# A change to a kernel

A Trainium2 kernel in Tile for eight cores. Each change is traced through the code before it is run; then its result is given, and at the end why.

## The inputs

From the reference program:

~~~python
kernel_name = 'mk_conv_preact_d1_conv_nchw64_01a86f'
~~~

The reference program's inputs, by name, type and shape, before any split over the cores:

~~~text
x: bfloat16 [2048, 64, 16, 16]
L0_conv_w_up: bfloat16 [64, 64, 4, 4]
L0_conv_b_up: bfloat16 [64]
L0_conv_w_left: bfloat16 [64, 64, 4, 4]
L0_conv_b_left: bfloat16 [64]
L0_conv_w_right: bfloat16 [64, 64, 4, 4]
L0_conv_b_right: bfloat16 [64]
~~~

## The kernel

This version passes the check below.

~~~python
import numpy as np
import concourse.bass as bass
from concourse import mybir
from concourse.libnrt import PhysicalAddress, logical_to_physical_core_id, get_dma_mask_from_physical
F32 = mybir.dt.float32
BF16 = mybir.dt.bfloat16
ACT = mybir.ActivationFunctionType
OP = mybir.AluOpType
ET = mybir.EngineType
N_ARMS = 128
ROUNDS = [2, 4, 5] + [8] * 16
OWN = 8
SLOTS = 4
STREAMS = 3
PF = 4
XBUFS = 5
PER = sum(ROUNDS)
PER0 = sum(ROUNDS[:OWN])
assert 7 * PER + PER0 == 1024
TAPS = {
    "up": [(0, 0), (0, 1), (1, 1), (2, 1), (2, 2)],
    "left": [(1, 1), (2, 0), (2, 1), (2, 2), (3, 1)],
    "right": [(1, 1), (2, 1), (2, 2), (2, 3), (3, 3)],
}
CONVS = ["up", "left", "right"]
ORG = {"up": (0, 0), "left": (1, 0), "right": (1, 1)}
ADDS = {
    "up": [(2, 0, 3, 2, 1, 6), (3, 0, 2, 2, 1, 6), (1, 1, 2, 6, 3, 3)],
    "left": [(2, 0, 2, 2, 1, 6), (3, 1, 2, 2, 1, 6), (1, 1, 2, 5, 2, 4), (0, 1, 2, 7, 4, 2)],
    "right": [(2, 0, 2, 2, 1, 6), (3, 0, 2, 2, 1, 6), (1, 0, 2, 5, 3, 4), (0, 1, 2, 7, 3, 2), (4, 7, 1, 0, 0, 1)],
}
WRAPS = [
    (6 * 18 + 0, 6 * 18 + 12, 37, 4),
    (6 * 18 + 13, 6 * 18 + 1, 37, 4),
    (7 * 18 + 13, 7 * 18 + 1, 74, 2),
    (1 * 18 + 5, 13 * 18 + 5, 20, 4),
    (1 * 18 + 3, 13 * 18 + 15, 17, 4),
    (14 * 18 + 16, 2 * 18 + 4, 17, 4),
    (14 * 18 + 5, 2 * 18 + 5, 20, 4),
    (4 * 18 + 10, 16 * 18 + 10, 1, 1),
    (14 * 18 + 6, 2 * 18 + 6, 1, 1),
    (4 * 18 + 1, 16 * 18 + 13, 1, 1),
    (14 * 18 + 15, 2 * 18 + 3, 1, 1),
]
def input_shard_spec():
    return {}
def view(ap, off, dims):
    return bass.AP(ap.tensor, ap.offset + off, [ap.ap[0], *dims])
class Arm:
    def __init__(self, arm):
        self.rank = arm.logical % 8
        base = arm.logical - self.rank
        phys = [logical_to_physical_core_id(base + q, arm.node_id_4) for q in range(8)]
        masks = [get_dma_mask_from_physical(phys[q], phys[0]) for q in range(8)]
        root = PhysicalAddress.from_phys(phys[0], node_id=arm.node_id_4)
        self.to_root = dict(pid=root.pnc, routing_id=root.rid, dma_engine_mask=masks[self.rank])
        self.incs = [bin(m).count("1") for m in masks]
def kernel(tc, ins, outs):
    nc = tc.nc
    x, out = ins["x"], outs[0]
    xv = x[:, :, :, :].rearrange("(j b) c h w -> (b c) j (h w)", b=2)
    ov = out[:, :, :, :].rearrange("(j b) c h w -> (b c) j (h w)", b=2)
    import ml_dtypes
    eye = nc.inline_tensor(np.eye(64, dtype=ml_dtypes.bfloat16), name="eye")
    R = len(ROUNDS)
    offs = [sum(ROUNDS[:k]) for k in range(R)]
    def at(r, k):
        o = (PER0 + (r - 1) * PER if r else 0) + offs[k]
        return slice(o, o + ROUNDS[k])
    with (
        tc.sbuf_pool(name="const", bufs=1) as cp,
        tc.sbuf_pool(name="xp", bufs=1) as xp,
        tc.sbuf_pool(name="recv", bufs=SLOTS) as rp,
        tc.sbuf_pool(name="small", bufs=4) as sp,
        tc.psum_pool(name="ps", bufs=2) as pp,
        tc.psum_pool(name="pst", bufs=1) as pt,
    ):
        scratch = rp.tile([128, 7, 2048], BF16, name="recv")
        wsb = scratch[0:64, :3, :]
        bsb = cp.tile([1, 3, 2, 64], BF16, name="bsb")
        eyesb = cp.tile([64, 64], BF16, name="eyesb")
        wl = cp.tile([128, 3, 5, 128], BF16, name="wl")
        ones = cp.tile([1, 512], BF16, name="ones")
        warm = cp.tile([1, 1], F32, name="warm")
        ys = [cp.tile([128, 8, 18, 18], BF16, name=f"y{i}") for i in range(3)]
        xbuf = [xp.tile([128, 8, 256], BF16, name=f"xt{i}") for i in range(XBUFS)]
        small = ROUNDS.index(8)
        xts = [cp.tile([128, P, 256], BF16, name=f"xs{P}") for P in ROUNDS[:small]]
        xts += [xbuf[i % XBUFS] for i in range(R - small)]
        def load_w(eng, v):
            wd = ins["L0_conv_w_" + CONVS[v]][:, :, :, :].rearrange("o c h w -> o (c h w)")
            eng.dma_start(
                out=wsb[:, v].rearrange("o (b f) -> o b f", b=2),
                in_=bass.AP(wd.tensor, wd.offset, [wd.ap[0], [0, 2], wd.ap[1]]),
            )
        with tc.manual_schedule(engines={ET.SP, ET.Activation}):
            nc.scalar.dma_start(out=eyesb[:], in_=eye[:])
            load_w(nc.scalar, 0)
            for arm in tc.SwitchCoreId([ET.SP], n=N_ARMS):
                nc.sync.dma_start(out=xts[0][:], in_=xv[:, at(arm.logical % 8, 0)])
            load_w(nc.sync, 1)
            load_w(nc.sync, 2)
            for arm in tc.SwitchCoreId([ET.SP], n=N_ARMS):
                r = arm.logical % 8
                for k in range(1, PF if r else OWN):
                    nc.sync.dma_start(out=xts[k][:], in_=xv[:, at(r, k)])
        for v, n in enumerate(CONVS):
            bd = ins["L0_conv_b_" + n][:]
            nc.gpsimd.dma_start(out=bsb[:, v], in_=bass.AP(bd.tensor, bd.offset, [[0, 1], [0, 2], bd.ap[0]]))
        nc.vector.memset(ones[:], 1.0)
        nc.vector.memset(warm[:], 1.0)
        nc.scalar.activation(out=warm[:], in_=warm[:], func=ACT.Sqrt)
        nc.vector.memset(wl[0:64, :, :, 64:128], 0.0)
        nc.vector.memset(wl[64:128, :, :, 0:64], 0.0)
        for i, y in enumerate(ys):
            eng = nc.vector if i == 0 else nc.gpsimd
            eng.memset(view(y[:], 0, [[324, 8], [17 * 18, 2], [1, 18]]), 0.0)
            eng.memset(view(y[:], 0, [[324, 8], [18, 18], [17, 2]]), 0.0)
        def weights(v):
            wps = pp.tile([128, 5, 64], BF16, name="wps", tag=f"cv{v}")
            for t, (a, b) in enumerate(TAPS[CONVS[v]]):
                src = view(wsb, v * 2048 + a * 4 + b, [[16, 128]])
                nc.tensor.transpose(wps[:, t], src, eyesb[:])
            for p in (0, 64):
                half = (slice(p, p + 64), v, slice(None), slice(p, p + 64))
                if v == 1:
                    nc.scalar.copy(wl[half], wps[p : p + 64])
                else:
                    nc.vector.tensor_copy(wl[half], wps[p : p + 64])
        def stats(k):
            P, xt = ROUNDS[k], xts[k]
            st = sp.tile([128, 8, 6], F32, name="st")
            for j in range(P):
                nc.vector.bn_stats(out=st[:, j], in_=xt[:, j])
            sq = sp.tile([128, 8, 2], F32, name="sq")
            mean2 = view(st[:], 1, [[6, P], [3, 2]])
            m2 = view(st[:], 2, [[6, P], [3, 2]])
            nc.vector.tensor_tensor(out=sq[:, :P], in0=mean2, in1=mean2, op=OP.mult)
            nc.vector.scalar_tensor_tensor(out=m2, in0=m2, scalar=1.0 / 128, in1=sq[:, :P], op0=OP.mult, op1=OP.add)
            hs = sp.tile([128, 8, 2], F32, name="hs")
            tot = sp.tile([128, 8, 2], F32, name="tot")
            nc.vector.tensor_tensor(out=hs[:, :P], in0=st[:, :P, 1:3], in1=st[:, :P, 4:6], op=OP.add)
            nc.vector.stream_shuffle(out=sq[:, :P], in_=hs[:, :P], mask=[i ^ 1 for i in range(32)])
            nc.vector.tensor_tensor(out=tot[:, :P], in0=hs[:, :P], in1=sq[:, :P], op=OP.add)
            var = sp.tile([128, 8], F32, name="var")
            rstd = sp.tile([128, 8], F32, name="rstd")
            nmr = sp.tile([128, 8], F32, name="nmr")
            s1, s2 = tot[:, :P, 0], tot[:, :P, 1]
            nc.vector.scalar_tensor_tensor(out=var[:, :P], in0=s1, scalar=-1.0 / 16, in1=s1, op0=OP.mult, op1=OP.mult)
            nc.vector.scalar_tensor_tensor(out=var[:, :P], in0=s2, scalar=0.25, in1=var[:, :P], op0=OP.mult, op1=OP.add)
            nc.vector.tensor_scalar(out=var[:, :P], in0=var[:, :P], scalar1=0.0, scalar2=1e-5, op0=OP.max, op1=OP.add)
            nc.scalar.activation(out=var[:, :P], in_=var[:, :P], func=ACT.Sqrt)
            nc.vector.reciprocal(rstd[:, :P], var[:, :P])
            nc.vector.scalar_tensor_tensor(
                out=nmr[:, :P], in0=s1, scalar=-0.25, in1=rstd[:, :P], op0=OP.mult, op1=OP.mult
            )
            return rstd, nmr
        def normalize(k, rstd, nmr):
            P, xt, y = ROUNDS[k], xts[k], ys[k % 3]
            for j in range(P):
                nc.scalar.activation(
                    out=y[:, j, 1:17, 1:17],
                    in_=xt[:, j].rearrange("p (h w) -> p h w", h=16),
                    func=ACT.Identity,
                    bias=nmr[:, j : j + 1],
                    scale=rstd[:, j : j + 1],
                )
            for i, (d, s, step, n) in enumerate(WRAPS):
                copy = nc.vector.tensor_copy if k == 0 and i % 2 else nc.scalar.copy
                copy(view(y[:], d, [[324, P], [step, n]]), view(y[:], s, [[324, P], [step, n]]))
        def convs(k):
            P, xt, y = ROUNDS[k], xts[k], ys[k % 3]
            pss = []
            for v, n in enumerate(CONVS):
                ps = pp.tile([128, 8, 8, 8], F32, name="cps", tag=f"cv{v}")
                pss.append(ps)
                nc.tensor.matmul(
                    ps[:, :P], bsb[:, v].rearrange("a b o -> a (b o)"), ones[:, : P * 64], start=True, stop=False
                )
                for t, (a, b) in enumerate(TAPS[n]):
                    rhs = view(y[:], a * 18 + b, [[324, P], [36, 8], [2, 8]])
                    nc.tensor.matmul(ps[:, :P], wl[:, v, t], rhs, start=False, stop=t == 4)
            return pss
        def adds(k, pss):
            P, xt = ROUNDS[k], xts[k]
            for ps, n in zip(pss, CONVS):
                r0, c0 = ORG[n]
                for i, j, rows, di, dj, w in ADDS[n]:
                    pin = view(ps[:], i * 8 + j, [[64, P], [di * 8 + dj, rows], [1, w]])
                    xio = view(
                        xt[:], (2 * i + r0) * 16 + 2 * j + c0, [[256, P], [di * 32 + dj * 2, rows], [2, w]]
                    )
                    nc.vector.tensor_tensor(out=xio, in0=xio, in1=pin, op=OP.add)
        def exchange(k):
            P, xt, f = ROUNDS[k], xts[k], k + PF
            recv = rp.tile([128, 7, 2048], BF16, name="recv")
            with tc.collective(
                replica_groups=[list(range(8))],
                shared_outs=[recv[:]],
                sems=2,
                alternate_barrier_sems=True,
                stream=f"s{k % STREAMS}",
            ) as cc:
                for arm in tc.SwitchCoreId([ET.Pool, ET.SP], n=N_ARMS):
                    me = Arm(arm)
                    r = me.rank
                    if r:
                        send = cc.remote_dma(
                            recv[:, r - 1, : P * 256],
                            xt[:, :P].rearrange("p j f -> p (j f)"),
                            remote_sem=cc.sems[r // 4],
                            **me.to_root,
                        )
                        if f < R:
                            with tc.issue_after(send.ins):
                                nc.gpsimd.dma_start(out=xts[f][:, : ROUNDS[f]], in_=xv[:, at(r, f)])
                    else:
                        cc.wait_entry_barrier(synchronizes=[recv[:]])
                        cc.wait_inc(cc.sems[0], sum(me.incs[1:4]), acquire=[recv[:, :3]])
                        cc.wait_inc(cc.sems[1], sum(me.incs[4:]), acquire=[recv[:, 3:]])
                        if k < OWN:
                            nc.sync.dma_start(out=ov[:, at(0, k)], in_=xt[:, :P])
                        for q in range(1, 8):
                            nc.sync.dma_start(
                                out=ov[:, at(q, k)],
                                in_=recv[:, q - 1, : P * 256].rearrange("p (j f) -> p j f", f=256),
                            )
        with tc.manual_schedule(engines={ET.PE, ET.DVE, ET.Activation}):
            warmup = pt.tile([128, 512], F32, name="warmup")
            for _ in range(9):
                nc.tensor.matmul(warmup[:], ones[:, :128], ones[:], start=True, stop=True)
            weights(1)
            norm = stats(0)
            weights(0)
            weights(2)
            normalize(0, *norm)
            for k in range(R):
                pss = convs(k)
                if k + 1 < R:
                    normalize(k + 1, *stats(k + 1))
                adds(k, pss)
                exchange(k)
~~~

## The check

Each version is built for the chip and then run in the instruction-level simulator with its race detector on. The run must end, and the outputs must be finite and agree with the reference within bounds. A version can fail by a data race, a semaphore race, a deadlock, NaN or inf, wrong values, a read of memory that it has not written, or a refusal by the build. The simulator fills memory that was never written with NaN and refuses most reads of bytes that still belong to an earlier tile. Tile gives a tile its slot at its first write; tiles of one tag take their slots in the order in which the code first writes them, while other ready work may be reordered; a deadlock over slots is found when the kernel is built.

## Change 1, to the kernel above

~~~diff
--- before.py
+++ after.py
@@ -8,12 +8,13 @@
 OP = mybir.AluOpType
 ET = mybir.EngineType
 N_ARMS = 128
-ROUNDS = [2, 4, 5] + [8] * 16
-OWN = 8
+ROUNDS = [2, 3, 4, 5, 7] + [8] * 15
+OWN = 7
+SMALL = 5
 SLOTS = 4
 STREAMS = 3
-PF = 4
-XBUFS = 5
+PF = 5
+XBUFS = 7
 PER = sum(ROUNDS)
 PER0 = sum(ROUNDS[:OWN])
 assert 7 * PER + PER0 == 1024
@@ -84,9 +85,8 @@
         warm = cp.tile([1, 1], F32, name="warm")
         ys = [cp.tile([128, 8, 18, 18], BF16, name=f"y{i}") for i in range(3)]
         xbuf = [xp.tile([128, 8, 256], BF16, name=f"xt{i}") for i in range(XBUFS)]
-        small = ROUNDS.index(8)
-        xts = [cp.tile([128, P, 256], BF16, name=f"xs{P}") for P in ROUNDS[:small]]
-        xts += [xbuf[i % XBUFS] for i in range(R - small)]
+        xts = [cp.tile([128, P, 256], BF16, name=f"xs{P}") for P in ROUNDS[:SMALL]]
+        xts += [xbuf[i % XBUFS] for i in range(R - SMALL)]
         def load_w(eng, v):
             wd = ins["L0_conv_w_" + CONVS[v]][:, :, :, :].rearrange("o c h w -> o (c h w)")
             eng.dma_start(
@@ -107,15 +107,20 @@
         for v, n in enumerate(CONVS):
             bd = ins["L0_conv_b_" + n][:]
             nc.gpsimd.dma_start(out=bsb[:, v], in_=bass.AP(bd.tensor, bd.offset, [[0, 1], [0, 2], bd.ap[0]]))
-        nc.vector.memset(ones[:], 1.0)
-        nc.vector.memset(warm[:], 1.0)
-        nc.scalar.activation(out=warm[:], in_=warm[:], func=ACT.Sqrt)
-        nc.vector.memset(wl[0:64, :, :, 64:128], 0.0)
-        nc.vector.memset(wl[64:128, :, :, 0:64], 0.0)
-        for i, y in enumerate(ys):
-            eng = nc.vector if i == 0 else nc.gpsimd
-            eng.memset(view(y[:], 0, [[324, 8], [17 * 18, 2], [1, 18]]), 0.0)
-            eng.memset(view(y[:], 0, [[324, 8], [18, 18], [17, 2]]), 0.0)
+        for y, j in [(ys[1], 0), (ys[2], 0), (ys[0], 2)]:
+            nc.gpsimd.memset(view(y[:], j * 324, [[324, 8 - j], [17 * 18, 2], [1, 18]]), 0.0)
+            nc.gpsimd.memset(view(y[:], j * 324, [[324, 8 - j], [18, 18], [17, 2]]), 0.0)
+        def prepare():
+            nc.vector.memset(ones[:], 1.0)
+            nc.vector.memset(warm[:], 1.0)
+            nc.scalar.activation(out=warm[:], in_=warm[:], func=ACT.Sqrt)
+            nc.vector.memset(view(ys[0][:], 0, [[324, 2], [17 * 18, 2], [1, 18]]), 0.0)
+            nc.vector.memset(wl[0:64, :, :, 64:128], 0.0)
+            nc.vector.memset(view(ys[0][:], 0, [[324, 2], [18, 18], [17, 2]]), 0.0)
+            nc.vector.memset(wl[64:128, :, :, 0:64], 0.0)
+        def warmup(n):
+            for _ in range(n):
+                nc.tensor.matmul(heat[:], ones[:, :128], ones[:], start=True, stop=True)
         def weights(v):
             wps = pp.tile([128, 5, 64], BF16, name="wps", tag=f"cv{v}")
             for t, (a, b) in enumerate(TAPS[CONVS[v]]):
@@ -130,31 +135,42 @@
         def stats(k):
             P, xt = ROUNDS[k], xts[k]
             st = sp.tile([128, 8, 6], F32, name="st")
-            for j in range(P):
-                nc.vector.bn_stats(out=st[:, j], in_=xt[:, j])
+            return st, [lambda j=j: nc.vector.bn_stats(out=st[:, j], in_=xt[:, j]) for j in range(P)]
+        def moments(k, st):
+            P = ROUNDS[k]
             sq = sp.tile([128, 8, 2], F32, name="sq")
-            mean2 = view(st[:], 1, [[6, P], [3, 2]])
-            m2 = view(st[:], 2, [[6, P], [3, 2]])
-            nc.vector.tensor_tensor(out=sq[:, :P], in0=mean2, in1=mean2, op=OP.mult)
-            nc.vector.scalar_tensor_tensor(out=m2, in0=m2, scalar=1.0 / 128, in1=sq[:, :P], op0=OP.mult, op1=OP.add)
             hs = sp.tile([128, 8, 2], F32, name="hs")
             tot = sp.tile([128, 8, 2], F32, name="tot")
-            nc.vector.tensor_tensor(out=hs[:, :P], in0=st[:, :P, 1:3], in1=st[:, :P, 4:6], op=OP.add)
-            nc.vector.stream_shuffle(out=sq[:, :P], in_=hs[:, :P], mask=[i ^ 1 for i in range(32)])
-            nc.vector.tensor_tensor(out=tot[:, :P], in0=hs[:, :P], in1=sq[:, :P], op=OP.add)
             var = sp.tile([128, 8], F32, name="var")
             rstd = sp.tile([128, 8], F32, name="rstd")
             nmr = sp.tile([128, 8], F32, name="nmr")
+            mean2 = view(st[:], 1, [[6, P], [3, 2]])
+            m2 = view(st[:], 2, [[6, P], [3, 2]])
             s1, s2 = tot[:, :P, 0], tot[:, :P, 1]
-            nc.vector.scalar_tensor_tensor(out=var[:, :P], in0=s1, scalar=-1.0 / 16, in1=s1, op0=OP.mult, op1=OP.mult)
-            nc.vector.scalar_tensor_tensor(out=var[:, :P], in0=s2, scalar=0.25, in1=var[:, :P], op0=OP.mult, op1=OP.add)
-            nc.vector.tensor_scalar(out=var[:, :P], in0=var[:, :P], scalar1=0.0, scalar2=1e-5, op0=OP.max, op1=OP.add)
-            nc.scalar.activation(out=var[:, :P], in_=var[:, :P], func=ACT.Sqrt)
-            nc.vector.reciprocal(rstd[:, :P], var[:, :P])
-            nc.vector.scalar_tensor_tensor(
-                out=nmr[:, :P], in0=s1, scalar=-0.25, in1=rstd[:, :P], op0=OP.mult, op1=OP.mult
-            )
-            return rstd, nmr
+            sq, hs, tot, var, rstd, nmr = sq[:, :P], hs[:, :P], tot[:, :P], var[:, :P], rstd[:, :P], nmr[:, :P]
+            stt = nc.vector.scalar_tensor_tensor
+            swap = [i ^ 1 for i in range(32)]
+            def root():
+                nc.vector.tensor_scalar(out=var, in0=var, scalar1=0.0, scalar2=1e-5, op0=OP.max, op1=OP.add)
+                nc.scalar.activation(out=var, in_=var, func=ACT.Sqrt)
+            return (rstd, nmr), [
+                lambda: nc.vector.tensor_tensor(out=sq, in0=mean2, in1=mean2, op=OP.mult),
+                lambda: stt(out=m2, in0=m2, scalar=1.0 / 128, in1=sq, op0=OP.mult, op1=OP.add),
+                lambda: nc.vector.tensor_tensor(out=hs, in0=st[:, :P, 1:3], in1=st[:, :P, 4:6], op=OP.add),
+                lambda: nc.vector.stream_shuffle(out=sq, in_=hs, mask=swap),
+                lambda: nc.vector.tensor_tensor(out=tot, in0=hs, in1=sq, op=OP.add),
+                lambda: stt(out=var, in0=s1, scalar=-1.0 / 16, in1=s1, op0=OP.mult, op1=OP.mult),
+                lambda: stt(out=var, in0=s2, scalar=0.25, in1=var, op0=OP.mult, op1=OP.add),
+                root,
+                lambda: None,
+                lambda: nc.vector.reciprocal(rstd, var),
+                lambda: stt(out=nmr, in0=s1, scalar=-0.25, in1=rstd, op0=OP.mult, op1=OP.mult),
+            ]
+        def weave(one, two):
+            for i in range(max(len(one), len(two))):
+                for steps in (one, two):
+                    if i < len(steps):
+                        steps[i]()
         def normalize(k, rstd, nmr):
             P, xt, y = ROUNDS[k], xts[k], ys[k % 3]
             for j in range(P):
@@ -183,6 +199,7 @@
             return pss
         def adds(k, pss):
             P, xt = ROUNDS[k], xts[k]
+            steps = []
             for ps, n in zip(pss, CONVS):
                 r0, c0 = ORG[n]
                 for i, j, rows, di, dj, w in ADDS[n]:
@@ -190,7 +207,10 @@
                     xio = view(
                         xt[:], (2 * i + r0) * 16 + 2 * j + c0, [[256, P], [di * 32 + dj * 2, rows], [2, w]]
                     )
-                    nc.vector.tensor_tensor(out=xio, in0=xio, in1=pin, op=OP.add)
+                    steps.append(
+                        lambda xio=xio, pin=pin: nc.vector.tensor_tensor(out=xio, in0=xio, in1=pin, op=OP.add)
+                    )
+            return steps
         def exchange(k):
             P, xt, f = ROUNDS[k], xts[k], k + PF
             recv = rp.tile([128, 7, 2048], BF16, name="recv")
@@ -215,6 +235,8 @@
                             with tc.issue_after(send.ins):
                                 nc.gpsimd.dma_start(out=xts[f][:, : ROUNDS[f]], in_=xv[:, at(r, f)])
                     else:
+                        if OWN <= f < SMALL + XBUFS:
+                            nc.gpsimd.memset(xts[f][:], 0.0)
                         cc.wait_entry_barrier(synchronizes=[recv[:]])
                         cc.wait_inc(cc.sems[0], sum(me.incs[1:4]), acquire=[recv[:, :3]])
                         cc.wait_inc(cc.sems[1], sum(me.incs[4:]), acquire=[recv[:, 3:]])
@@ -225,18 +247,33 @@
                                 out=ov[:, at(q, k)],
                                 in_=recv[:, q - 1, : P * 256].rearrange("p (j f) -> p j f", f=256),
                             )
+        heat = pt.tile([128, 512], F32, name="heat")
         with tc.manual_schedule(engines={ET.PE, ET.DVE, ET.Activation}):
-            warmup = pt.tile([128, 512], F32, name="warmup")
-            for _ in range(9):
-                nc.tensor.matmul(warmup[:], ones[:, :128], ones[:], start=True, stop=True)
-            weights(1)
-            norm = stats(0)
-            weights(0)
-            weights(2)
+            prepare()
+            warmup(8)
+            st, steps = stats(0)
+            weave(steps, [])
+            norm, steps = moments(0, st)
+            weave(steps, [])
+            for v in (1, 0, 2):
+                weights(v)
+                warmup(1)
             normalize(0, *norm)
+            warmup(3)
+            st, steps = stats(1)
+            weave(steps, [])
             for k in range(R):
-                pss = convs(k)
+                add = adds(k, convs(k))
                 if k + 1 < R:
-                    normalize(k + 1, *stats(k + 1))
-                adds(k, pss)
+                    norm, steps = moments(k + 1, st)
+                    st, more = stats(k + 2) if k + 2 < R else (None, [])
+                    if k == 0:
+                        weave(steps, add)
+                        weave(more, [])
+                    else:
+                        weave(steps, more)
+                        weave(add, [])
+                    normalize(k + 1, *norm)
+                else:
+                    weave(add, [])
                 exchange(k)
~~~

### Trace

1. Diff, in order.
   - Constants: `ROUNDS = [2, 3, 4, 5, 7] + [8] * 15`, `OWN = 7`, `SMALL = 5`, `PF = 5`, `XBUFS = 7`.
   - `xts`: five small tiles, then `xbuf[i % 7]`.
   - Border memsets of `ys` are split between GpSimd and a new `prepare()` on VectorE; `ones`, `warm` and the `wl` zeros move into it.
   - `warmup(n)` writes `heat`.
   - `stats` returns closures; new `moments`, `weave`; `adds` returns closures.
   - `exchange`: a GpSimd memset of `xts[f]` in the rank 0 arm.
   - Main loop: statistics run two rounds ahead, woven with moments after k = 0.

2. Counts. PER = 21 + 120 = 141, PER0 = 21 + 16 = 37, and 7·141 + 37 = 1024, so the assertion holds. R = 20. Rank 0 owns 0..36; rank r starts at 37 + (r−1)·141; rank 7 ends at 883 + 141 = 1024. Every image is covered once. `SMALL` equals `ROUNDS.index(8)`. The largest matmul is 8·64 = 512 fp32 columns, one bank; P = 7 gives 448.

3. Space, per partition: recv 4·7·4096 = 114688; ys 15552; small x tiles 21·512 = 10752; xbuf 7·4096 = 28672; constants about 5800; small pool 4·480 = 1920. That is about 177400 bytes against roughly 208 KiB usable. PSUM: three `cv` tags with two banks each plus `heat` is seven of eight banks.

4. Which bytes does rank 0 read in rounds it does not own? It loads `range(1, OWN)`, that is xts[1..6], plus xts[0]. xts[5] and xts[6] are xbuf0 and xbuf1, so xbuf2..6 (xts[7..11]) get no load there. The new guard `if OWN <= f < SMALL + XBUFS` is 7 ≤ f < 12, hit at k = 2..6, and each memset writes the whole `xts[f][:]`. The first reader of xts[7] is `stats(7)`, emitted in trip k = 5; its memset is emitted in `exchange(2)`. For xts[11], memset at k = 6, read at k = 9. xts[12] is xbuf0, holding rank 0's round 5. All seven buffers are written before being read.

5. Do the zeros give inf? var is clamped with `OP.max` to 0 and gets 1e-5 added, so rstd is about 316 and nmr is 0. y is 0 and the convolution gives the bias; later reuses normalize finite numbers. These rounds are never stored, since `if k < OWN` guards the store. The memset is legal on GpSimd: SBUF, bf16, all 128 partitions. The Pool arm exists because of `[ET.Pool, ET.SP]`. The consumer on VectorE depends on it through the same tile, with Tile tracking the write; that the writer differs by arm (Pool compute against DMA) is the new element. How the switch joins its arms is not printed, but DMA loads of the same tile occur there in only some arms already.

6. Other ranks' loads. Initially xts[0..4]. `exchange(0)` loads f = 5, `exchange(7)` loads f = 12 into xbuf0, whose last users are round 5's statistics, normalize, adds and send, all emitted two trips earlier. `exchange(14)` loads f = 19; k = 15 gives 20, stopped by `if f < R`. Reader side: `stats(k+2)` in trip k reads a load from `exchange(k-3)`; stats(5) in trip 3 uses the load of trip 0. Emitted in the right order every time.

7. Could that lookahead close a cycle? VectorE in trip k waits for load k+2, queued behind send k−3, which needs `adds(k-3)`, earlier on VectorE. The send also needs rank 0's entry barrier, hence a free recv slot there, which needs older stores on SP and the older sends. None of these needs trip k. Rank 0's own memsets wait for no older reader, as xbuf2..6 are fresh. No cycle.

8. Weaving. `moments` has eleven steps, including `lambda: None`; their own order is the old order. The names `sq, hs, tot, ...` are rebound to slices after `s1, s2` and before any closure runs, so the closures see the slices; `mean2` and `m2` view the `st` passed in. In `root`, VectorE writes var, ScalarE takes the square root, then `reciprocal` reads it: Tile adds those waits. The Trainium skill says the DRAIN does not make a same-engine read-after-write safe, so back-to-back dependents need a semaphore; none is written by hand here, and Tile generates them from the accesses.

9. k = 0: `weave(steps, add)` mixes 11 moment steps with 3 + 4 + 5 = 12 adds. Adds touch xts[0] and PSUM; moments touch round 1's small tiles. Then `more` = stats(2) on xts[2]. Disjoint. k = 8: moments(9) with eight bn_stats of xts[10] = xbuf5, while adds(8) writes xts[8] = xbuf3. k = 18: `st, more = None, []`, moments(19) use the old `st` because the call precedes the rebinding. k = 19: only adds. The closures bind `j=j`, `xio=xio, pin=pin`, so no late-binding fault arises.

10. Small slots: each tag gets one tile per round with 4 bufs. `st` of round k+2 is written while k+1's is read: two live. rstd and nmr of k+1 are read by `normalize(k+1)` in the same trip. Enough.

11. Borders. ys[0] images 0 and 1 on VectorE with counts 2; images 2..7 on GpSimd with offset 2·324 and count 6, ending at 2592 elements. Round 0 has P = 2, so VectorE's half covers it; round 3 (P = 5) uses ys[0] too and meets the GpSimd half through tracked dependencies. ys[1] and ys[2] are complete.

12. Start-up. `prepare()` writes `ones` before `warmup(8)`. `wl` zero blocks and copied blocks are disjoint. `heat` has its own bank, no other engine reads it, and its `start=True` clears bits in that bank only; the Trainium skill confines the zero region to the bank holding the output. ScalarE order is warm root, root(0), weights(1) copy, normalize(0): each waits only for earlier work. VectorE's stats(1) waits on an initial SP load. No cycle through the manual orders.

13. PSUM rotation: wps takes one slot of each tag, cps(0) the other, cps(1) waits for the wps copies, cps(2) for adds(0). convs(2) comes after adds(0) in program order.

14. Forecast: no fault found. The riskiest access is rank 0's reading of xts[7..11], closed by `nc.gpsimd.memset(xts[f][:], 0.0)` under its exact range; the remaining doubt is the join of arms that write one tile by different engines. A pass is expected.

Verdict before the run: it passes the check (chance of passing: 85 in 100).

### Result

The version passed the check.

## Why change 1 passed

A near version read memory that it had not written, or went out of bounds:

~~~text
concourse.bass_interp.WorkerFailure: Worker process crashed during simulation: 1 (exit code 1), 2 (exit code 1), 3 (exit code 1), 4 (exit code 1), 5 (exit code 1), 6 (exit code 1), 7 (exit code 1), 8 (exit code 1)
Worker 1 raised RuntimeError: Attempt to read data for sbuf tensor y0_118 (id: 12) accessed memory that's partially uninitialized
(The other workers' errors are in this exception's `raised`, and on stderr.)
~~~

From that version to this one:

~~~diff
--- before.py
+++ after.py
@@ -108,7 +108,7 @@
             bd = ins["L0_conv_b_" + n][:]
             nc.gpsimd.dma_start(out=bsb[:, v], in_=bass.AP(bd.tensor, bd.offset, [[0, 1], [0, 2], bd.ap[0]]))
-        for y in ys[1:]:
-            nc.gpsimd.memset(view(y[:], 0, [[324, 8], [17 * 18, 2], [1, 18]]), 0.0)
-            nc.gpsimd.memset(view(y[:], 0, [[324, 8], [18, 18], [17, 2]]), 0.0)
+        for y, j in [(ys[1], 0), (ys[2], 0), (ys[0], 2)]:
+            nc.gpsimd.memset(view(y[:], j * 324, [[324, 8 - j], [17 * 18, 2], [1, 18]]), 0.0)
+            nc.gpsimd.memset(view(y[:], j * 324, [[324, 8 - j], [18, 18], [17, 2]]), 0.0)
         def prepare():
             nc.vector.memset(ones[:], 1.0)
~~~

The easiest place to break was the zero border of `ys[0]`. The old code cleared the borders of all eight images of `y0` on VectorE. The change leaves VectorE, in `prepare()`, only a `[324, 2]` pattern: images 0 and 1, enough for round 0 with P = 2. `ys[0]` is used again in round 3, where P = 5, and from round 6 on with 8 images. `normalize` writes the interior `1:17, 1:17`, and `WRAPS` copies only some border positions, while `convs` reads taps from the padded 18 by 18 image. Border elements of images 2 to 7 that no wrap fills therefore need the memset.

The line that supplies it is `for y, j in [(ys[1], 0), (ys[2], 0), (ys[0], 2)]`, with offset `j * 324` and count `8 - j`: images 2 to 7 on GpSimd. The near version looped over `ys[1:]` only, so those images kept unwritten border bytes. Its message names tensor `y0_118` as "partially uninitialized"; the message does not name the instruction, but the first code to read those bytes is round 3's convolution, since every source in `WRAPS` lies in the interior that `normalize` writes. The deciding rule, that unwritten bytes may as a rule not be read, comes from the check's text and the message.

The other new read, rank 0's xts[7..11], is closed by `OWN <= f < SMALL + XBUFS`.

On a chip. No chip run of this version is shown, and a pass in the simulator leaves that open.

The trace in hindsight. The forecast was right. Step 11 decided it: offset 648, count 6, end 2592 elements, with round 3 as the first reader of the GpSimd half; all recount correctly. Step 4's range k = 2..6 for f = 7..11 also recounts.

Step 6 is false in "emitted two trips earlier": `exchange(7)` loads xbuf0, and round 5's adds and send stand in trip 5, so two trips holds for those, but its statistics stand in trip 3 and its normalize in trip 4. The order still holds.

Step 5's remark on the join of arms rested on unprinted code, as did step 8's reliance on generated waits; the pass settles both for the simulator only. Step 14 named the xts reads as riskiest; the near version broke at the border step 11 had closed.

To carry over. When a memset of a rotated buffer is split between engines or narrowed to the first round's size, check that the pieces together cover every image that the largest later round reads, borders included.
